# A change to a kernel

A Trainium2 kernel in raw Bass. Each change is traced through the code before it is run; then its result is given, and at the end why.

## The inputs

The reference program's inputs, by name, type and shape:

~~~text
x: float32 [2048, 64]
adj: int32 [2048, 2048]
L0_gnn_W: float32 [64, 64]
L0_gnn_a: float32 [128, 1]
L1_gnn_w_k: float32 [64, 8]
L1_gnn_w_q: float32 [64, 8]
L2_gnn_W: float32 [64, 64]
L2_gnn_a: float32 [128, 1]
L3_gnn_W: float32 [64, 64]
L3_gnn_a: float32 [128, 1]
~~~

## The kernel

This version passes the check below. Parts that the changes do not touch are left out, as marked.

~~~python
from contextlib import ExitStack
import concourse.bass as bass
from concourse import mybir
ALU = mybir.AluOpType
ACT = mybir.ActivationFunctionType
F32 = mybir.dt.float32
BF16 = mybir.dt.bfloat16
F16 = mybir.dt.float16
F8 = mybir.dt.float8e4
U8 = mybir.dt.uint8
AX_X = mybir.AxisListType.X
def graph_layers(nc, x_in, adj_in, weights_in, out, slopes):
    PART = 128
    F = 64
    N = x_in.shape[1] // F * PART
    NT = N // PART
    GT = 4
    NG = NT // GT
    GW = GT * PART
    FV = F + 1
    E = 8
    NL = 3
    LW = 2 * F + 2
    STACK = 9 * E
    STACKM = STACK + 3
    SCORE_SCALE = 1.0 / float(E) ** 0.5
    LN_EPS = 1e-5
    LENGTH_BOUND = float(F) ** 0.5 * 1.001
    BEHIND = 3
    HALF = F * 2
    VP = 2 * FV
    PART_SCALE = 2.0 ** 12
    LN_PART_SCALE = 12 * 0.6931471805599453
    ROUNDING = 2.0 ** -8
    HIDE = 2.0 ** 40
    with ExitStack() as ctx:
        def sb(name, shape, dt):
            return ctx.enter_context(nc.sbuf_tensor(name, shape, dt))
        def sem(name):
            return ctx.enter_context(nc.semaphore(name))
# ... lines 41 to 44 left out
        val = sb("val", [PART, 2, NT, FV], F32)
        wts = sb("wts", [F, NL * LW + 2 * E], F32)
# ... lines 47 to 56 left out
        xT = sb("xT", [PART, NG, GW], F32)
# ... lines 58 to 60 left out
        kT, qT = stackT[0:STACKM, 0], stackT[0:STACKM, 1]
        prob16 = prob[:, :, :, :].bitcast(F16).rearrange("p g t (a i) -> p g t a i", a=2)
        val16 = val[:, :, :, :].bitcast(F16)
# ... lines 64 to 77 left out
        stats = sb("stats", [PART, 2, GT, 6], F32)
        mv = sb("mv", [PART, 2, GT, 2], F32)
        v, rstd = (sb(n, [PART, 2, 2, GT], F32) for n in ("v", "rstd"))
        kq = sb("kq", [PART, 3, GT, 2 * E], F32)
        kq_part = sb("kq_part", [PART, 3, GT, 2 * E], BF16)
        k_stack = sb("k_stack", [PART, NT, STACKM], BF16)
        q_stack = y[:, :, :].bitcast(BF16)[:, :, 0:STACKM]
        mx = sb("mx", [PART, 3, NT], F32)
        psum = ctx.enter_context(nc.psum_tensor("psum", [PART, 8, 512], F32))
        TR, SRC, WH, MISC = 4, 5, 6, 7
        def acc(b):
            return psum[:, 2 + b % 2, 0:GT * FV].rearrange("p (t f) -> p t f", f=FV)
        def first_sums(q):
            return psum[:, q // 2, (q % 2) * VP:(q % 2) * VP + HALF + 1]
        def product_sums(k, q):
            return psum[:, k % 2, q * HALF:(q + 1) * HALF]
        def wh(b):
            return psum[:, b, 0:GT * (F + 2)].rearrange("p (t f) -> p t f", f=F + 2)
        def tiles(g):
            return slice(g * GT, (g + 1) * GT)
        def src_bank(k):
            return psum[:, (SRC, WH, TR, MISC)[k] if k < NG else SRC, :]
        def turn_bank(n):
            return psum[0:F, (TR, SRC, WH, MISC)[n] if n < NG else TR, :]
        SLOT = [0, 1, 0]
# ... lines 103 to 121 left out
        shift_ready = sem("shift_ready")
        tr_done = sem("tr_done")
        xT_ready = sem("xT_ready")
# ... lines 125 to 147 left out
        x_ready = sem("x_ready")
        hn_ready = sem("hn_ready")
        kq_done = sem("kq_done")
        kq_step = sem("kq_step")
        stacks_ready = sem("stacks_ready")
        stackT_done = sem("stackT_done")
        stackT_ready = sem("stackT_ready")
        parts_step = sem("parts_step")
# ... lines 156 to 166 left out
        mT_done = sem("mT_done")
        mT_ready = sem("mT_ready")
# ... lines 169 to 172 left out
        pa_ready = sem("pa_ready")
        va_done = sem("va_done")
        va_read = sem("va_read")
        rows_ready = sem("rows_ready")
        va_part = sem("va_part")
        va_ready = sem("va_ready")
        res_ready = sem("res_ready")
        def norm_at(layer, g):
            return layer * NG + g
        def turn_at(al, g):
            return {0: 0, "h": 1, 1: 2, 2: 3}[al] * NG + g
        LAYER = [0, 2, 3]
        TERM = [1.0, 0.5, 0.0, 1.0 / 6.0]
        block = ctx.enter_context(nc.Block())
        @block.sync
        def _(sp):
            sp.dma_start(x[:, :, :], x_in.rearrange("p (t f) -> p t f", f=F)).then_inc(x_loaded, 16)
            sp.dma_start(wts[:, :], weights_in).then_inc(w_loaded, 16)
            for g in range(NG):
                sp.wait_ge(x_ready, 3 * NG + g + 1)
                sp.dma_start(out[:, g * GT * F:(g + 1) * GT * F],
                             x[:, tiles(g), :].rearrange("p t f -> p (t f)")).then_inc(stored, 16)
            sp.wait_ge(stored, 16 * NG)
        def norm_pool(pool, layer, g):
            i = norm_at(layer, g)
            b = i % 2
            if layer == 0:
                pool.wait_ge(length_ready, 4 * (g + 1))
                pool.tensor_tensor(rstd[:, b], v[:, b], powers[:, 0:2, :], ALU.pow).then_inc(rstd_ready, 1)
            else:
                pool.wait_ge(mv_ready, i + 1)
                pool.tensor_scalar(v[:, b, 0, :], mv[:, b, :, 1], LN_EPS, None, ALU.add).then_inc(v_ready, 1)
                pool.wait_ge(v_ready, i + 1 - NG)
                pool.tensor_tensor(rstd[:, b, 0, :], v[:, b, 0, :], powers[:, 0, :], ALU.pow).then_inc(rstd_ready, 1)
        @block.gpsimd
        def _(pool):
            pool.memset(ident[:, :], 0.0).then_inc(zeroed, 1)
            for g in range(NG):
                for c in range(4):
                    pool.dma_start(adj[:, g, 4 * c:4 * c + 4, :],
                                   adj_in[g, :, 4 * c * GW:(4 * c + 4) * GW].rearrange("p (t i) -> p t i", i=GW),
                                   max_dma_last_dim=8192).then_inc(adj_loaded[4 * g + c], 16)
                    if g == 0 and c == 0:
                        pool.wait_ge(zeroed, 1)
                        pool.affine_select(out=ident[:, :], in_=ident[:, :], compare_op=ALU.not_equal, fill=1.0,
                                           base=0, pattern=[[-1, PART]], channel_multiplier=1).then_inc(ident_ready, 1)
            pool.wait_ge(wnorm_ready, 1)
            pool.tensor_tensor(w_norm2[:, 1:NL], w_norm[:, 1:NL], powers[:, 2, 0:NL - 1], ALU.pow).then_inc(wnorm_ready, 1)
            pool.wait_ge(wnorm_ready, 2)
            pool.tensor_scalar(shift[:, 1:NL, 0], w_norm2[:, 1:NL], LENGTH_BOUND, 1e-6, ALU.mult, ALU.add).then_inc(bound_ready, 1)
            for layer in range(4):
                for g in range(NG):
                    norm_pool(pool, layer, g)
        def turned_act(act, n, g):
            act.wait_ge(tr_done, n + 1)
            act.activation(xT[0:F, g, :], turn_bank(n), ACT.Copy).then_inc(xT_ready, 1)
        def weights_act(act, al, g):
            k = al * NG + g
            act.wait_ge(shift_ready, 3 * (al + 1))
            act.wait_ge(d_ready, k + 1)
            act.activation(b_col[:, al % 2, tiles(g)], d_col[:, tiles(g)], ACT.Exp, bias=shift[:, al, 2:3],
                           scale=1.0 - slopes[al]).then_inc(b_ready, 1)
            act.activation(val[:, SLOT[al], tiles(g), F], d_col[:, tiles(g)], ACT.Exp, bias=shift[:, al, 3:4],
                           scale=slopes[al]).then_inc(weight_ready, 1)
        def row_act(act, al, g):
            k = al * NG + g
            act.wait_ge(src_done, k + 1)
            act.activation(r_row[:, g, :], src_bank(k), ACT.Relu, bias=shift[:, al, 1:2],
                           scale=1.0 - slopes[al]).then_inc(relu_ready, 1)
            act.wait_ge(relu_ready, k + 1)
            act.activation(r_row[:, g, :], r_row[:, g, :], ACT.Exp, scale=-1.0).then_inc(r_ready, 1)
        def elu_act(act, al, g):
            k = al * NG + g
            act.wait_ge(h_ready, k + 1)
            act.activation(e[:, k % 2], h[:, k % 2], ACT.Relu, scale=-1.0).then_inc(neg_ready, 1)
            act.wait_ge(neg_ready, k + 1)
            act.activation(e[:, k % 2], e[:, k % 2], ACT.Exp, scale=-1.0).then_inc(e_ready, 1)
        def next_inputs_act(act, al, g):
            turned_act(act, turn_at(al, g), g)
            weights_act(act, al, g)
            row_act(act, al, g)
        def hide_act(act, g):
            act.wait_ge(p_ready, (g + 1) * NT)
            for c in range(4):
                t = slice(4 * c, 4 * c + 4)
                act.activation(hidden[:, g, t, :], adj[:, g, t, :], ACT.Copy, bias=-1.0, saturate=False).then_inc(hidden_ready, 1)
        def show_act(act, g):
            for c in range(4):
                t = slice(4 * c, 4 * c + 4)
                act.activation(adj[:, g, t, :], hidden[:, g, t, :], ACT.Copy, bias=1.0).then_inc(adj_back, 1)
        def sums_act(act, k):
            act.wait_ge(sums_done, k + 1)
            if k > 1:
                act.wait_ge(acc_done, k - 1)
            act.activation(sumsT[0:FV, k % 2, :], psum[0:FV, k % 2, :], ACT.Copy).then_inc(sumsT_ready, 1)
        def layer1_act(act):
            for g in range(NG):
                if g == NG - 1:
                    turned_act(act, turn_at("h", g), g)
                for which, dst in ((0, kT), (1, qT)):
                    act.wait_ge(stackT_done, 2 * g + which + 1)
                    act.activation(dst[0:STACKM, g, :], turned_stack(which), ACT.Copy).then_inc(stackT_ready, 1)
            for n in range(NT * 2):
                if not copied_by_act(n):
# ... lines 277 to 281 left out
                else:
                    to = max_stage[:, copies(n) % 2]
                    if copies(n) > 4:
                        act.wait_ge(rowmax_ready, nth_copied(copies(n) - 2) - 1)
                act.activation(to, max_pair(n), ACT.Copy).then_inc(max_copied, 1)
            for g in range(NG):
                act.wait_ge(mT_done, g + 1)
                act.activation(kT[0:STACKM, g, :], turned_stack(g % 2), ACT.Copy).then_inc(mT_ready, 1)
            for n in range(NG * NT // 2):
                act.wait_ge(scores_done, n + 1)
                if n > 2:
# ... lines 293 to 301 left out
        def max_pair(n):
            return psum[:, 2 * (n % 4):2 * (n % 4) + 2, :]
        def copied_by_act(n):
            return n % 4 != 3
        def copies(n):
            return n + 1 - (n + 1) // 4
        def nth_copied(i):
            return i - 1 + (i - 1) // 3
        def pair(n):
            return psum[:, 2 + 2 * (n % 3):4 + 2 * (n % 3), :]
        def attention(n):
            g, c = divmod(n, NT // 2)
            return prob16[:, g, 2 * c:2 * c + 2]
        def part_by_act(n):
            return n % 2 == 1
        def turned_stack(which):
            return psum[0:STACKM, [SRC, MISC][which], :].bitcast(BF16)[:, 0:GW]
        @block.scalar
        def _(act):
            act.wait_ge(consts_ready, 1)
            for g in range(NG):
                turned_act(act, turn_at(0, g), g)
            for g in range(NG):
                weights_act(act, 0, g)
            for g in range(NG):
                row_act(act, 0, g)
            for g in range(NG):
                sums_act(act, g)
                if g > 0:
                    turned_act(act, turn_at("h", g - 1), g - 1)
                elu_act(act, 0, g)
                if g < NG - 1:
                    hide_act(act, g)
            layer1_act(act)
            for al in range(1, NL):
                for g in range(NG):
                    sums_act(act, al * NG + g)
                    elu_act(act, al, g)
                    if al == 1:
                        next_inputs_act(act, 2, g)
        def block_dve(dve, al, g, jt):
            if jt == 0:
                dve.wait_ge(r_ready, al * NG + g + 1)
                if al > 0:
                    dve.wait_ge(adj_back, 4 * (g + 1))
                if al == 1:
                    dve.wait_ge(va_done, 3 * NG + g + 1)
                if al == 2:
                    dve.wait_ge(sums_done, NG + g + 1)
            if jt % GT == 0:
                dve.wait_ge(b_ready, al * NG + jt // GT + 1)
                if al == 0:
                    dve.wait_ge(adj_loaded[4 * g + jt // 4], 16)
            dve.scalar_tensor_tensor(out=prob[:, g, jt, :], in0=r_row[:, g, :], scalar=b_col[:, al % 2, jt:jt + 1],
                                     in1=adj[:, g, jt, :], op0=ALU.max, op1=ALU.mult).then_inc(p_ready, 1)
# ... lines 357 to 376 left out
        def layer_norm_dve(dve, layer, g, step):
            i = norm_at(layer, g)
            b = i % 2
            if step == 0:
                dve.wait_ge(y_ready, i + 1)
                for q in range(GT):
                    last = dve.bn_stats(stats[:, b, q, :], y[:, g * GT + q, :])
                last.then_inc(stats_ready, 1)
            if step == 1:
                dve.wait_ge(stats_ready, i + 1)
                for q in range(GT):
                    last = dve.bn_aggr(mv[:, b, q, :], stats[:, b, q, :])
                last.then_inc(mv_ready, 1)
                if layer == 0:
                    variance = mv[:, b, :, 1]
                    dve.wait_ge(mv_ready, i + 1)
                    dve.tensor_scalar(v[:, b, 0, :], variance, LN_EPS, None, ALU.add).then_inc(length_ready, 1)
                    dve.wait_ge(length_ready, 4 * g + 1)
                    dve.reciprocal(v[:, b, 1, :], v[:, b, 0, :]).then_inc(length_ready, 1)
                    dve.wait_ge(length_ready, 4 * g + 2)
                    dve.scalar_tensor_tensor(out=v[:, b, 1, :], in0=variance, scalar=float(F), in1=v[:, b, 1, :],
                                             op0=ALU.mult, op1=ALU.mult).then_inc(length_ready, 1)
                    dve.wait_ge(length_ready, 4 * g + 3)
                    dve.tensor_scalar(v[:, b, 1, :], v[:, b, 1, :], 1e-24, None, ALU.max).then_inc(length_ready, 1)
            if step == 2:
                dve.wait_ge(mv_ready, i + 1)
                dve.wait_ge(rstd_ready, i + 1)
                for q in range(GT):
                    last = dve.tensor_scalar(x[:, g * GT + q, :], y[:, g * GT + q, :], mv[:, b, q, 0:1],
                                             rstd[:, b, 0, q:q + 1], ALU.subtract, ALU.mult)
                last.then_inc(x_ready, 1)
        def unit_rows_dve(dve, g):
            dve.wait_ge(x_ready, g + 1)
            dve.tensor_tensor(y[:, tiles(g), :], x[:, tiles(g), :],
                              rstd[:, norm_at(0, g) % 2, 1, :].unsqueeze(2).to_broadcast([PART, GT, F]),
                              ALU.mult).then_inc(hn_ready, 1)
        def d_dve(dve, al, g):
            dve.wait_ge(wh_done, al * NG + g + 1)
            dve.tensor_copy(d_col[:, tiles(g)], wh(g if al == 0 else WH)[:, :, F + 1]).then_inc(d_ready, 1)
        def values_dve(dve, al, g):
            dve.wait_ge(weight_ready, al * NG + g + 1)
            v_g = val[:, SLOT[al], tiles(g), :]
            dve.tensor_tensor(v_g[:, :, 0:F], wh(g if al == 0 else WH)[:, :, 0:F],
                              v_g[:, :, F:F + 1].to_broadcast([PART, GT, F]), ALU.mult).then_inc(val_ready, 1)
        def split_rows_dve(dve, g):
            dve.wait_ge(hn_ready, g + 1)
            rows = y[:, tiles(g), :]
            v16 = val16[:, 1, tiles(g), :]
            dve.tensor_scalar(v16[:, :, 0:F], rows, PART_SCALE, None, ALU.mult).then_inc(parts_step, 1)
            dve.wait_ge(parts_step, 2 * g + 1)
            dve.scalar_tensor_tensor(out=v16[:, :, F:HALF], in0=rows, scalar=PART_SCALE, in1=v16[:, :, 0:F],
                                     op0=ALU.mult, op1=ALU.subtract).then_inc(parts_step, 1)
        def keys_dve(dve, g):
            src = psum[:, WH, 0:GT * 2 * E].rearrange("p (t f) -> p t f", f=2 * E)
            dve.wait_ge(kq_done, g + 1)
            n = 6 * g
            dve.tensor_copy(kq[:, 0], src).then_inc(kq_step, 1)
            for a in range(3):
                n += 1
                dve.wait_ge(kq_step, n)
                dve.tensor_copy(kq_part[:, a], kq[:, a]).then_inc(kq_step, 1)
                if a < 2:
                    n += 1
                    dve.wait_ge(kq_step, n)
                    dve.tensor_tensor(kq[:, a + 1], kq[:, a], kq_part[:, a], ALU.subtract).then_inc(kq_step, 1)
            dve.wait_ge(kq_step, n + 1)
            ks = k_stack[:, tiles(g), 0:STACK].rearrange("p t (a c e) -> p t a c e", a=3, c=3)
            qs = q_stack[:, tiles(g), 0:STACK].rearrange("p t (a c e) -> p t a c e", a=3, c=3)
            for a in range(3):
                dve.tensor_copy(ks[:, :, a, :, :], kq_part[:, a, :, 0:E].unsqueeze(2).to_broadcast([PART, GT, 3, E]))
                last = dve.tensor_copy(qs[:, :, :, a, :],
                                       kq_part[:, a, :, E:2 * E].unsqueeze(2).to_broadcast([PART, GT, 3, E]))
            last = dve.memset(q_stack[:, tiles(g), STACK:STACKM], 1.0)
            last.then_inc(stacks_ready, 1)
        BESIDE = {6: "elu0", 7: "elu1", 8: "elu2", 9: "elu3", 10: "norm0", 11: "norm1", 13: "norm2",
                  14: "unit", 15: "split", 19: "d", 20: "values", 22: "keys"}
        BESIDE_EARLY = {4: "elu0", 5: "elu1", 6: "elu2", 7: "elu3", 8: "norm0", 9: "norm1", 10: "norm2",
                        11: "d, values"}
        BESIDE_LAST = {1: "elu0", 2: "elu1", 3: "hide0, elu2", 4: "elu3", 5: "norm0", 7: "norm1", 8: "hide1",
                       9: "norm2", 10: "unit", 11: "hide2, split", 12: "hide3, keys"}
        def group_step_dve(dve, al, g, at):
            schedule = BESIDE if g < NG - 1 or al == 2 else BESIDE_LAST if al == 0 else BESIDE_EARLY
            for what in schedule.get(at, "").split(", "):
                step = int(what[-1]) if what[-1:].isdigit() else 0
                if what.startswith("elu"):
                    elu_dve(dve, al, g, step)
                if what.startswith("norm"):
                    layer_norm_dve(dve, LAYER[al], g, step)
                if what.startswith("hide"):
                    hide_dve(dve, step)
                if al == 0 and what == "unit":
                    unit_rows_dve(dve, g)
                if al == 0 and what == "split":
                    split_rows_dve(dve, g)
                if al == 0 and what == "keys":
                    keys_dve(dve, g)
                if al == 1 and what == "d":
                    d_dve(dve, 2, g)
                if al == 1 and what == "values":
                    values_dve(dve, 2, g)
        def hide_dve(dve, c):
            t = slice(4 * c, 4 * c + 4)
            dve.tensor_scalar(hidden[:, NG - 1, t, :], adj[:, NG - 1, t, :], -1.0, None, ALU.add,
                              saturate=False).then_inc(hidden_last, 1)
# ... lines 481 to 485 left out
                    if n >= (k + 1) * NT:
                        group_step_dve(dve, al, g, n - (k + 1) * NT)
        def product_dve(dve, n, g):
            k = n * NG + g
            b = k % 2
            rows = h[:, b]
            v16 = val16[:, n % 2, tiles(g), :]
            dve.wait_ge(va_done, k + 1)
            if n == 0:
                for c in range(2):
                    sums = psum[:, c, 0:2 * VP].rearrange("p (t f) -> p t f", f=VP)
                    dve.reciprocal(rinv[:, g * GT + 2 * c:g * GT + 2 * c + 2], sums[:, :, HALF])
                    last = dve.tensor_reduce(e[:, b, 2 * c:2 * c + 2, :], sums[:, :, 0:HALF].rearrange("p t (a f) -> p t f a", a=2),
                                             AX_X, ALU.add)
            else:
                last = dve.tensor_reduce(e[:, b], psum[:, b, :].rearrange("p (t a f) -> p t f a", t=GT, a=2), AX_X, ALU.add)
            last.then_inc(va_read, 1)
            dve.wait_ge(va_read, k + 1)
            dve.tensor_tensor(rows, e[:, b], rinv[:, tiles(g)].unsqueeze(2).to_broadcast([PART, GT, F]),
                              ALU.mult).then_inc(rows_ready, 1)
            dve.wait_ge(rows_ready, k + 1)
            if n < 3:
                dve.tensor_copy(v16[:, :, 0:F], rows).then_inc(va_part, 1)
                dve.wait_ge(va_part, k + 1)
                dve.tensor_tensor(v16[:, :, F:HALF], rows, v16[:, :, 0:F], ALU.subtract).then_inc(va_ready, 1)
            if n == 2:
                return
            before = x if n == 0 else y
            if n > 0:
                dve.wait_ge(res_ready, (NG if n == 3 else 0) + g + 1)
            dve.scalar_tensor_tensor(out=y[:, tiles(g), :], in0=rows, scalar=TERM[n] / PART_SCALE,
                                     in1=before[:, tiles(g), :], op0=ALU.mult,
                                     op1=ALU.add).then_inc(y_ready if n == 3 else res_ready, 1)
        def layer1_dve(dve):
# ... lines 520 to 553 left out
            for n in range(NG * NT // 2):
                g, c = divmod(n, NT // 2)
                to = attention(n)
                if part_by_act(n):
                    dve.wait_ge(part_act, n // 2 + 1)
                else:
                    dve.wait_ge(exp_done, n + 1)
                    dve.tensor_copy(to[:, :, 0, :], att_stage[n % 3]).then_inc(part_dve, 1)
                    dve.wait_ge(part_dve, n // 2 + 1)
                dve.tensor_tensor(to[:, :, 1, :], att_stage[n % 3], to[:, :, 0, :], ALU.subtract).then_inc(pa_ready, 1)
                if g > 0 and c == BEHIND - 1:
                    product_dve(dve, 0, g - 1)
            product_dve(dve, 0, NG - 1)
            for n in range(1, 4):
                for g in range(NG):
                    product_dve(dve, n, g)
                    if n == 3:
                        for step in range(3):
                            layer_norm_dve(dve, 1, g, step)
                        d_dve(dve, 1, g)
                        values_dve(dve, 1, g)
                        for jt in range(g * GT, (g + 1) * GT):
                            block_dve(dve, 1, 0, jt)
        @block.vector
        def _(dve):
            dve.memset(ones[:, :], 1.0)
# ... lines 580 to 626 left out
        def turn_pe(pe, n, src, g, given, count):
            pe.wait_ge(given, count)
            if n >= NG:
                pe.wait_ge(xT_ready, n)
            if n == NG:
                pe.wait_ge(relu_ready, NG)
            for q in range(GT):
                last = pe.transpose(turn_bank(n)[:, q * PART:(q + 1) * PART], src[:, g * GT + q, 0:F], ident[:, :])
            last.then_inc(tr_done, 1)
        def wh_pe(pe, al, g):
            k = al * NG + g
            pe.wait_ge(xT_ready, turn_at(al, g) + 1)
            if al > 0 and g > 0:
                pe.wait_ge(val_ready, k)
            for q in range(GT):
                last = pe.matmul(wh(g if al == 0 else WH)[:, q, :], xT[0:F, g, q * PART:(q + 1) * PART], w_ext[:, al, :],
                                 start=(q == 0), stop=(q == GT - 1), skip_group_check=True)
            last.then_inc(wh_done, 1)
        def src_pe(pe, al, g):
            k = al * NG + g
            if al == 0:
                pe.wait_ge(xT_ready, NG)
            else:
                pe.wait_ge(relu_ready, k)
            pe.matmul(src_bank(k), w_src[:, al, :], xT[0:F, g, :], start=True, stop=True).then_inc(src_done, 1)
        def group_pe(pe, al, g):
            if al == 0:
                turn_pe(pe, turn_at("h", g), y, g, hn_ready, g + 1)
                pe.wait_ge(xT_ready, turn_at("h", g) + 1)
                if g > 0:
                    pe.wait_ge(stacks_ready, g)
                for q in range(GT):
                    last = pe.matmul(psum[:, WH, q * 2 * E:(q + 1) * 2 * E], xT[0:F, g, q * PART:(q + 1) * PART],
                                     wts[:, NL * LW:NL * LW + 2 * E], start=(q == 0), stop=(q == GT - 1),
                                     skip_group_check=True)
                last.then_inc(kq_done, 1)
            if al == 1:
                turn_pe(pe, turn_at(2, g), x, g, x_ready, 2 * NG + g + 1)
                wh_pe(pe, 2, g)
                src_pe(pe, 2, g)
        def turn_back_pe(pe, k):
            pe.wait_ge(sumsT_ready, k + 1)
            if k > 1:
                pe.wait_ge(h_ready, k - 1)
            for q in range(GT):
                last = pe.transpose(acc(k)[:, q, :], sumsT[0:FV, k % 2, q * PART:(q + 1) * PART], ident[0:FV, 0:FV])
            last.then_inc(acc_done, 1)
        def group_sums_pe(pe, al, g):
            k = al * NG + g
            for jt in range(NT):
                pe.wait_ge(p_ready, k * NT + jt + 1)
                if jt % GT == 0:
                    pe.wait_ge(val_ready, al * NG + jt // GT + 1)
                if jt == 0 and al == 0:
                    pe.wait_ge(val_ready, NG)
                if jt == 0 and al == 1:
                    pe.wait_ge(va_read, 4 * NG)
                if jt == 0 and k > 1:
                    pe.wait_ge(sumsT_ready, k - 1)
                last = pe.matmul(psum[0:FV, k % 2, :], val[:, SLOT[al], jt, :], prob[:, g, jt, :],
                                 start=(jt == 0), stop=(jt == NT - 1))
                if jt == NT - 1:
                    last.then_inc(sums_done, 1)
                if jt == 1 and (g > 0 or al == 2):
                    turn_back_pe(pe, k - 1)
                if al == 0 and jt == 2 and g > 1:
                    group_pe(pe, 0, g - 2)
                if al == 1 and jt == 11 and g == 0:
                    inputs_pe(pe, 1, NG - 1)
                if al == 1 and jt == 14 and g > 0:
                    group_pe(pe, 1, g - 1)
                if al == 2 and jt == 11 and g == 0:
                    group_pe(pe, 1, NG - 1)
            if g == NG - 1 and al != 1:
                turn_back_pe(pe, k)
            if g == NG - 1 and al == 0:
                group_pe(pe, 0, NG - 2)
        def turn_stack_pe(pe, which, g, stack):
            for q in range(GT):
                last = pe.transpose(turned_stack(which)[:, q * PART:(q + 1) * PART], stack[:, g * GT + q, :], identb[:, :])
            return last
        def layer1_pe(pe):
            for g in range(NG):
                if g == NG - 1:
                    group_pe(pe, 0, g)
                pe.wait_ge(stacks_ready, g + 1)
                if g == 0:
                    pe.wait_ge(relu_ready, NG)
                for which, stack in ((0, k_stack), (1, q_stack)):
# ... lines 716 to 738 left out
                last.then_inc(rowmax_turned, 1)
            for g in range(NG):
                pe.wait_ge(m_step, 5)
                if g > 1:
                    pe.wait_ge(mT_ready, g - 1)
                turn_stack_pe(pe, g % 2, g, k_stack).then_inc(mT_done, 1)
            pe.wait_ge(mT_ready, NG)
            pairs = NT // 2
            for n in range(NG * pairs + BEHIND):
                if n < NG * pairs:
                    if n > 2:
                        pe.wait_ge(exp_done, n - 2)
                    for a in range(2):
                        last = scores_pe(pe, pair(n)[:, a, :], 2 * (n % pairs) + a, n // pairs, STACKM)
                    last.then_inc(scores_done, 1)
                if n >= BEHIND:
                    g, c = divmod(n - BEHIND, pairs)
                    pe.wait_ge(pa_ready, n - BEHIND + 1)
                    if c == 0 and g > 0:
                        pe.wait_ge(va_read, g)
                    for jt in (2 * c, 2 * c + 1):
                        for q in range(GT):
# ... lines 761 to 766 left out
            for n in range(1, 4):
                for g in range(NG):
                    k = n * NG + g
                    pe.wait_ge(va_read, max(k - 1, NG))
                    for q in range(GT):
                        for jt in range(NT):
                            if g == 0 and q == 0 and jt % GT == 0:
                                pe.wait_ge(va_ready, (n - 1) * NG + jt // GT + 1)
                            for a in range(2):
                                last = pe.matmul(product_sums(k, q), prob16[:, g, jt, a, q * PART:(q + 1) * PART],
                                                 val16[:, (n + 1) % 2, jt, 0:HALF], start=(q == 0 and jt == 0 and a == 0),
                                                 stop=(jt == NT - 1 and a == 1), skip_group_check=True)
                    last.then_inc(va_done, 1)
                    if n == 3 and g > 0:
                        inputs_pe(pe, 1, g - 1)
        def scores_pe(pe, to, jt, g, rows):
            pe.matmul(to, hide[:, :], hidden[:, g, jt, :], start=True, stop=False)
            return pe.matmul(to, qT[0:rows, jt // GT, (jt % GT) * PART:(jt % GT + 1) * PART], kT[0:rows, g, :],
                             start=False, stop=True)
        def inputs_pe(pe, al, g):
            turn_pe(pe, turn_at(al, g), x, g, x_ready, NG * (LAYER[al] - 1) + g + 1)
            wh_pe(pe, al, g)
            src_pe(pe, al, g)
        @block.tensor
        def _(pe):
            pe.wait_ge(ident_ready, 1)
            pe.wait_ge(x_loaded, 16)
            for g in range(NG):
                turn_pe(pe, turn_at(0, g), x, g, x_loaded, 16)
            pe.wait_ge(arep_ready, 1)
            pe.wait_ge(w_loaded, 16)
            for al in range(NL):
                last = pe.matmul(psum[0:F, al, 0:PART + 2], wts[:, al * LW + F:al * LW + 2 * F], a_rep[al],
                                 start=True, stop=True)
            last.then_inc(wa_done, 1)
            pe.wait_ge(wcopy_ready, 1)
            for g in range(NG):
                wh_pe(pe, 0, g)
            for g in range(NG - 1):
                src_pe(pe, 0, g)
            pe.wait_ge(wsq_ready, 1)
            pe.wait_ge(consts_ready, 1)
            pe.matmul(psum[:, MISC, 256:256 + NL - 1], ones[:, :], w_dst2[:, 1:NL], start=True, stop=True).then_inc(wnorm_done, 1)
            pe.wait_ge(dmax_part, 1)
            pe.wait_ge(wnorm_ready, 1)
            pe.transpose(psum[0:1, MISC, 0:PART], dmax[:, :], ident[:, :]).then_inc(dmax_turned, 1)
            pe.wait_ge(dmax_one, 1)
            pe.matmul(psum[:, MISC, 384:385], ones[0:1, :], dmax1[:, :], start=True, stop=True).then_inc(dmax_spread, 1)
            pe.wait_ge(dmax_ready, 1)
            src_pe(pe, 0, 3)
            for al in range(NL):
                for g in range(NG):
                    group_sums_pe(pe, al, g)
                if al == 0:
                    layer1_pe(pe)
def kernel(x, adj, L0_gnn_W, L0_gnn_a, L1_gnn_w_k, L1_gnn_w_q, L2_gnn_W, L2_gnn_a, L3_gnn_W, L3_gnn_a):
# ... lines 823 to 838 left out
    args = [nc.dram_tensor(name, a.shape, _mybir.dt.from_np(a.dtype), kind="ExternalInput").ap()
            for name, a in arrays.items()]
    out = nc.dram_tensor("out_rows", x_rows.shape, _mybir.dt.float32, kind="ExternalOutput").ap()
# ... lines 842 to 845 left out
~~~

## The check

Each version is built for the chip and then run in the instruction-level simulator with its race detector on. The run must end, and the outputs must be finite and agree with the reference within bounds. A version can fail by a data race, a semaphore race, a deadlock, NaN or inf, wrong values, a read of memory that it has not written, or a refusal by the build. The simulator fills memory that was never written with NaN and refuses most reads of bytes that still belong to an earlier tile.

## Change 1, to the kernel above

~~~diff
--- before.py
+++ after.py
@@ -78,6 +78,7 @@
         stats = sb("stats", [PART, 2, GT, 6], F32)
         mv = sb("mv", [PART, 2, GT, 2], F32)
         v, rstd = (sb(n, [PART, 2, 2, GT], F32) for n in ("v", "rstd"))
+        h_scaled = sb("h_scaled", [PART, GT, F], F32)
         kq = sb("kq", [PART, 3, GT, 2 * E], F32)
         kq_part = sb("kq_part", [PART, 3, GT, 2 * E], BF16)
         k_stack = sb("k_stack", [PART, NT, STACKM], BF16)
@@ -148,7 +149,10 @@
         x_ready = sem("x_ready")
         hn_ready = sem("hn_ready")
         kq_done = sem("kq_done")
+        kq_read = sem("kq_read")
         kq_step = sem("kq_step")
+        kq_last_step = sem("kq_last_step")
+        stacks_last = sem("stacks_last")
         stacks_ready = sem("stacks_ready")
         stackT_done = sem("stackT_done")
         stackT_ready = sem("stackT_ready")
@@ -204,6 +208,33 @@
                 pool.tensor_scalar(v[:, b, 0, :], mv[:, b, :, 1], LN_EPS, None, ALU.add).then_inc(v_ready, 1)
                 pool.wait_ge(v_ready, i + 1 - NG)
                 pool.tensor_tensor(rstd[:, b, 0, :], v[:, b, 0, :], powers[:, 0, :], ALU.pow).then_inc(rstd_ready, 1)
+        def split_rows(engine, g):
+            rows = y[:, tiles(g), :]
+            v16 = val16[:, 1, tiles(g), :]
+            scaled = h_scaled[:, :, :]
+            engine.wait_ge(hn_ready, g + 1)
+            engine.tensor_scalar(scaled, rows, PART_SCALE, None, ALU.mult).then_inc(parts_step, 1)
+            engine.wait_ge(parts_step, 3 * g + 1)
+            engine.tensor_copy(v16[:, :, 0:F], scaled).then_inc(parts_step, 1)
+            engine.wait_ge(parts_step, 3 * g + 2)
+            engine.tensor_tensor(v16[:, :, F:HALF], scaled, v16[:, :, 0:F], ALU.subtract).then_inc(parts_step, 1)
+        def keys(engine, g, step, n, ready):
+            for a in range(3):
+                if a > 0:
+                    engine.wait_ge(step, n)
+                engine.tensor_copy(kq_part[:, a], kq[:, a]).then_inc(step, 1)
+                n += 1
+                if a < 2:
+                    engine.wait_ge(step, n)
+                    engine.tensor_tensor(kq[:, a + 1], kq[:, a], kq_part[:, a], ALU.subtract).then_inc(step, 1)
+                    n += 1
+            engine.wait_ge(step, n)
+            ks = k_stack[:, tiles(g), 0:STACK].rearrange("p t (a c e) -> p t a c e", a=3, c=3)
+            qs = q_stack[:, tiles(g), 0:STACK].rearrange("p t (a c e) -> p t a c e", a=3, c=3)
+            for a in range(3):
+                engine.tensor_copy(ks[:, :, a, :, :], kq_part[:, a, :, 0:E].unsqueeze(2).to_broadcast([PART, GT, 3, E]))
+                engine.tensor_copy(qs[:, :, :, a, :], kq_part[:, a, :, E:2 * E].unsqueeze(2).to_broadcast([PART, GT, 3, E]))
+            engine.memset(q_stack[:, tiles(g), STACK:STACKM], 1.0).then_inc(ready, 1)
         @block.gpsimd
         def _(pool):
             pool.memset(ident[:, :], 0.0).then_inc(zeroed, 1)
@@ -220,7 +251,13 @@
             pool.tensor_tensor(w_norm2[:, 1:NL], w_norm[:, 1:NL], powers[:, 2, 0:NL - 1], ALU.pow).then_inc(wnorm_ready, 1)
             pool.wait_ge(wnorm_ready, 2)
             pool.tensor_scalar(shift[:, 1:NL, 0], w_norm2[:, 1:NL], LENGTH_BOUND, 1e-6, ALU.mult, ALU.add).then_inc(bound_ready, 1)
-            for layer in range(4):
+            for g in range(NG):
+                norm_pool(pool, 0, g)
+                split_rows(pool, g)
+                if g < NG - 1:
+                    pool.wait_ge(kq_read, g + 1)
+                    keys(pool, g, kq_step, 5 * g, stacks_ready)
+            for layer in range(1, 4):
                 for g in range(NG):
                     norm_pool(pool, layer, g)
         def turned_act(act, n, g):
@@ -236,6 +273,7 @@
                            scale=slopes[al]).then_inc(weight_ready, 1)
         def row_act(act, al, g):
             k = al * NG + g
+            act.wait_ge(shift_ready, 3 * al + 1)
             act.wait_ge(src_done, k + 1)
             act.activation(r_row[:, g, :], src_bank(k), ACT.Relu, bias=shift[:, al, 1:2],
                            scale=1.0 - slopes[al]).then_inc(relu_ready, 1)
@@ -251,6 +289,12 @@
             turned_act(act, turn_at(al, g), g)
             weights_act(act, al, g)
             row_act(act, al, g)
+        def keys_act(act, g):
+            act.wait_ge(kq_done, g + 1)
+            if g > 0:
+                act.wait_ge(stacks_ready, g)
+            act.activation(kq[:, 0], psum[:, WH, 0:GT * 2 * E].rearrange("p (t f) -> p t f", f=2 * E),
+                           ACT.Copy).then_inc(kq_read, 1)
         def hide_act(act, g):
             act.wait_ge(p_ready, (g + 1) * NT)
             for c in range(4):
@@ -269,6 +313,7 @@
             for g in range(NG):
                 if g == NG - 1:
                     turned_act(act, turn_at("h", g), g)
+                    keys_act(act, g)
                 for which, dst in ((0, kT), (1, qT)):
                     act.wait_ge(stackT_done, 2 * g + which + 1)
                     act.activation(dst[0:STACKM, g, :], turned_stack(which), ACT.Copy).then_inc(stackT_ready, 1)
@@ -286,7 +331,7 @@
                 act.activation(to, max_pair(n), ACT.Copy).then_inc(max_copied, 1)
             for g in range(NG):
                 act.wait_ge(mT_done, g + 1)
-                act.activation(kT[0:STACKM, g, :], turned_stack(g % 2), ACT.Copy).then_inc(mT_ready, 1)
+                act.activation(kT[0:STACKM, g, :], turned_stack(2 + g), ACT.Copy).then_inc(mT_ready, 1)
             for n in range(NG * NT // 2):
                 act.wait_ge(scores_done, n + 1)
                 if n > 2:
@@ -315,20 +360,23 @@
         def part_by_act(n):
             return n % 2 == 1
         def turned_stack(which):
-            return psum[0:STACKM, [SRC, MISC][which], :].bitcast(BF16)[:, 0:GW]
+            return psum[0:STACKM, (SRC, MISC, 6, 7, 0, 1)[which], :].bitcast(BF16)[:, 0:GW]
         @block.scalar
         def _(act):
             act.wait_ge(consts_ready, 1)
             for g in range(NG):
                 turned_act(act, turn_at(0, g), g)
+            row_act(act, 0, 0)
             for g in range(NG):
                 weights_act(act, 0, g)
-            for g in range(NG):
+            for g in range(1, NG):
                 row_act(act, 0, g)
             for g in range(NG):
+                if g > 0:
+                    turned_act(act, turn_at("h", g - 1), g - 1)
                 sums_act(act, g)
                 if g > 0:
-                    turned_act(act, turn_at("h", g - 1), g - 1)
+                    keys_act(act, g - 1)
                 elu_act(act, 0, g)
                 if g < NG - 1:
                     hide_act(act, g)
@@ -418,42 +466,12 @@
             v_g = val[:, SLOT[al], tiles(g), :]
             dve.tensor_tensor(v_g[:, :, 0:F], wh(g if al == 0 else WH)[:, :, 0:F],
                               v_g[:, :, F:F + 1].to_broadcast([PART, GT, F]), ALU.mult).then_inc(val_ready, 1)
-        def split_rows_dve(dve, g):
-            dve.wait_ge(hn_ready, g + 1)
-            rows = y[:, tiles(g), :]
-            v16 = val16[:, 1, tiles(g), :]
-            dve.tensor_scalar(v16[:, :, 0:F], rows, PART_SCALE, None, ALU.mult).then_inc(parts_step, 1)
-            dve.wait_ge(parts_step, 2 * g + 1)
-            dve.scalar_tensor_tensor(out=v16[:, :, F:HALF], in0=rows, scalar=PART_SCALE, in1=v16[:, :, 0:F],
-                                     op0=ALU.mult, op1=ALU.subtract).then_inc(parts_step, 1)
-        def keys_dve(dve, g):
-            src = psum[:, WH, 0:GT * 2 * E].rearrange("p (t f) -> p t f", f=2 * E)
-            dve.wait_ge(kq_done, g + 1)
-            n = 6 * g
-            dve.tensor_copy(kq[:, 0], src).then_inc(kq_step, 1)
-            for a in range(3):
-                n += 1
-                dve.wait_ge(kq_step, n)
-                dve.tensor_copy(kq_part[:, a], kq[:, a]).then_inc(kq_step, 1)
-                if a < 2:
-                    n += 1
-                    dve.wait_ge(kq_step, n)
-                    dve.tensor_tensor(kq[:, a + 1], kq[:, a], kq_part[:, a], ALU.subtract).then_inc(kq_step, 1)
-            dve.wait_ge(kq_step, n + 1)
-            ks = k_stack[:, tiles(g), 0:STACK].rearrange("p t (a c e) -> p t a c e", a=3, c=3)
-            qs = q_stack[:, tiles(g), 0:STACK].rearrange("p t (a c e) -> p t a c e", a=3, c=3)
-            for a in range(3):
-                dve.tensor_copy(ks[:, :, a, :, :], kq_part[:, a, :, 0:E].unsqueeze(2).to_broadcast([PART, GT, 3, E]))
-                last = dve.tensor_copy(qs[:, :, :, a, :],
-                                       kq_part[:, a, :, E:2 * E].unsqueeze(2).to_broadcast([PART, GT, 3, E]))
-            last = dve.memset(q_stack[:, tiles(g), STACK:STACKM], 1.0)
-            last.then_inc(stacks_ready, 1)
         BESIDE = {6: "elu0", 7: "elu1", 8: "elu2", 9: "elu3", 10: "norm0", 11: "norm1", 13: "norm2",
-                  14: "unit", 15: "split", 19: "d", 20: "values", 22: "keys"}
+                  14: "unit", 19: "d", 20: "values"}
         BESIDE_EARLY = {4: "elu0", 5: "elu1", 6: "elu2", 7: "elu3", 8: "norm0", 9: "norm1", 10: "norm2",
                         11: "d, values"}
         BESIDE_LAST = {1: "elu0", 2: "elu1", 3: "hide0, elu2", 4: "elu3", 5: "norm0", 7: "norm1", 8: "hide1",
-                       9: "norm2", 10: "unit", 11: "hide2, split", 12: "hide3, keys"}
+                       9: "norm2", 10: "unit", 11: "hide2", 12: "hide3, keys"}
         def group_step_dve(dve, al, g, at):
             schedule = BESIDE if g < NG - 1 or al == 2 else BESIDE_LAST if al == 0 else BESIDE_EARLY
             for what in schedule.get(at, "").split(", "):
@@ -466,10 +484,11 @@
                     hide_dve(dve, step)
                 if al == 0 and what == "unit":
                     unit_rows_dve(dve, g)
-                if al == 0 and what == "split":
-                    split_rows_dve(dve, g)
                 if al == 0 and what == "keys":
-                    keys_dve(dve, g)
+                    dve.wait_ge(kq_read, NG)
+                    dve.wait_ge(stacks_ready, NG - 1)
+                    dve.wait_ge(parts_step, 3 * (NG - 1) + 1)
+                    keys(dve, g, kq_last_step, 0, stacks_last)
                 if al == 1 and what == "d":
                     d_dve(dve, 2, g)
                 if al == 1 and what == "values":
@@ -486,10 +505,11 @@
                     if n >= (k + 1) * NT:
                         group_step_dve(dve, al, g, n - (k + 1) * NT)
         def product_dve(dve, n, g):
+            product_sums_dve(dve, n, g)
+            product_rows_dve(dve, n, g)
+        def product_sums_dve(dve, n, g):
             k = n * NG + g
             b = k % 2
-            rows = h[:, b]
-            v16 = val16[:, n % 2, tiles(g), :]
             dve.wait_ge(va_done, k + 1)
             if n == 0:
                 for c in range(2):
@@ -500,6 +520,11 @@
             else:
                 last = dve.tensor_reduce(e[:, b], psum[:, b, :].rearrange("p (t a f) -> p t f a", t=GT, a=2), AX_X, ALU.add)
             last.then_inc(va_read, 1)
+        def product_rows_dve(dve, n, g):
+            k = n * NG + g
+            b = k % 2
+            rows = h[:, b]
+            v16 = val16[:, n % 2, tiles(g), :]
             dve.wait_ge(va_read, k + 1)
             dve.tensor_tensor(rows, e[:, b], rinv[:, tiles(g)].unsqueeze(2).to_broadcast([PART, GT, F]),
                               ALU.mult).then_inc(rows_ready, 1)
@@ -554,6 +579,8 @@
             for n in range(NG * NT // 2):
                 g, c = divmod(n, NT // 2)
                 to = attention(n)
+                if g > 0 and c == BEHIND - 1:
+                    product_sums_dve(dve, 0, g - 1)
                 if part_by_act(n):
                     dve.wait_ge(part_act, n // 2 + 1)
                 else:
@@ -561,19 +588,25 @@
                     dve.tensor_copy(to[:, :, 0, :], att_stage[n % 3]).then_inc(part_dve, 1)
                     dve.wait_ge(part_dve, n // 2 + 1)
                 dve.tensor_tensor(to[:, :, 1, :], att_stage[n % 3], to[:, :, 0, :], ALU.subtract).then_inc(pa_ready, 1)
-                if g > 0 and c == BEHIND - 1:
-                    product_dve(dve, 0, g - 1)
+                if g > 0 and c == BEHIND + 1:
+                    product_rows_dve(dve, 0, g - 1)
             product_dve(dve, 0, NG - 1)
             for n in range(1, 4):
                 for g in range(NG):
                     product_dve(dve, n, g)
                     if n == 3:
-                        for step in range(3):
-                            layer_norm_dve(dve, 1, g, step)
+                        early = range((g - 1) * GT, g * GT) if g > 0 else ()
+                        layer_norm_dve(dve, 1, g, 0)
+                        layer_norm_dve(dve, 1, g, 1)
+                        for jt in early[:2]:
+                            block_dve(dve, 1, 0, jt)
+                        layer_norm_dve(dve, 1, g, 2)
+                        for jt in early[2:]:
+                            block_dve(dve, 1, 0, jt)
                         d_dve(dve, 1, g)
                         values_dve(dve, 1, g)
-                        for jt in range(g * GT, (g + 1) * GT):
-                            block_dve(dve, 1, 0, jt)
+            for jt in range((NG - 1) * GT, NT):
+                block_dve(dve, 1, 0, jt)
         @block.vector
         def _(dve):
             dve.memset(ones[:, :], 1.0)
@@ -649,21 +682,20 @@
             else:
                 pe.wait_ge(relu_ready, k)
             pe.matmul(src_bank(k), w_src[:, al, :], xT[0:F, g, :], start=True, stop=True).then_inc(src_done, 1)
-        def group_pe(pe, al, g):
-            if al == 0:
-                turn_pe(pe, turn_at("h", g), y, g, hn_ready, g + 1)
-                pe.wait_ge(xT_ready, turn_at("h", g) + 1)
-                if g > 0:
-                    pe.wait_ge(stacks_ready, g)
-                for q in range(GT):
-                    last = pe.matmul(psum[:, WH, q * 2 * E:(q + 1) * 2 * E], xT[0:F, g, q * PART:(q + 1) * PART],
-                                     wts[:, NL * LW:NL * LW + 2 * E], start=(q == 0), stop=(q == GT - 1),
-                                     skip_group_check=True)
-                last.then_inc(kq_done, 1)
-            if al == 1:
-                turn_pe(pe, turn_at(2, g), x, g, x_ready, 2 * NG + g + 1)
-                wh_pe(pe, 2, g)
-                src_pe(pe, 2, g)
+        def keys_pe(pe, g):
+            pe.wait_ge(xT_ready, turn_at("h", g) + 1)
+            if g > 0:
+                pe.wait_ge(kq_read, g)
+            for q in range(GT):
+                last = pe.matmul(psum[:, WH, q * 2 * E:(q + 1) * 2 * E], xT[0:F, g, q * PART:(q + 1) * PART],
+                                 wts[:, NL * LW:NL * LW + 2 * E], start=(q == 0), stop=(q == GT - 1),
+                                 skip_group_check=True)
+            last.then_inc(kq_done, 1)
+        def turn_rows_pe(pe, al, g):
+            turn_pe(pe, turn_at(al, g), x, g, x_ready, NG * LAYER[al - 1] + g + 1 if al == 2 else NG + g + 1)
+        def inputs_pe(pe, al, g):
+            wh_pe(pe, al, g)
+            src_pe(pe, al, g)
         def turn_back_pe(pe, k):
             pe.wait_ge(sumsT_ready, k + 1)
             if k > 1:
@@ -679,8 +711,8 @@
                     pe.wait_ge(val_ready, al * NG + jt // GT + 1)
                 if jt == 0 and al == 0:
                     pe.wait_ge(val_ready, NG)
-                if jt == 0 and al == 1:
-                    pe.wait_ge(va_read, 4 * NG)
+                if jt == 0 and al == 1 and g < 2:
+                    pe.wait_ge(va_read, 4 * NG - 1 + g)
                 if jt == 0 and k > 1:
                     pe.wait_ge(sumsT_ready, k - 1)
                 last = pe.matmul(psum[0:FV, k % 2, :], val[:, SLOT[al], jt, :], prob[:, g, jt, :],
@@ -689,18 +721,26 @@
                     last.then_inc(sums_done, 1)
                 if jt == 1 and (g > 0 or al == 2):
                     turn_back_pe(pe, k - 1)
-                if al == 0 and jt == 2 and g > 1:
-                    group_pe(pe, 0, g - 2)
-                if al == 1 and jt == 11 and g == 0:
+                if al == 0 and g > 0 and jt == 15:
+                    turn_pe(pe, turn_at("h", g - 1), y, g - 1, hn_ready, g)
+                if al == 0 and g > 1 and jt == 1:
+                    keys_pe(pe, g - 2)
+                if al == 1 and g == 0 and jt == 7:
+                    turn_rows_pe(pe, 1, NG - 1)
+                if al == 1 and g == 0 and jt == 9:
                     inputs_pe(pe, 1, NG - 1)
-                if al == 1 and jt == 14 and g > 0:
-                    group_pe(pe, 1, g - 1)
-                if al == 2 and jt == 11 and g == 0:
-                    group_pe(pe, 1, NG - 1)
+                if al == 1 and g > 0 and jt == 13:
+                    turn_rows_pe(pe, 2, g - 1)
+                if al == 1 and g > 0 and jt == 15:
+                    inputs_pe(pe, 2, g - 1)
+                if al == 2 and g == 0 and jt == 9:
+                    turn_rows_pe(pe, 2, NG - 1)
+                if al == 2 and g == 0 and jt == 11:
+                    inputs_pe(pe, 2, NG - 1)
             if g == NG - 1 and al != 1:
                 turn_back_pe(pe, k)
             if g == NG - 1 and al == 0:
-                group_pe(pe, 0, NG - 2)
+                keys_pe(pe, NG - 2)
         def turn_stack_pe(pe, which, g, stack):
             for q in range(GT):
                 last = pe.transpose(turned_stack(which)[:, q * PART:(q + 1) * PART], stack[:, g * GT + q, :], identb[:, :])
@@ -708,8 +748,11 @@
         def layer1_pe(pe):
             for g in range(NG):
                 if g == NG - 1:
-                    group_pe(pe, 0, g)
-                pe.wait_ge(stacks_ready, g + 1)
+                    turn_pe(pe, turn_at("h", g), y, g, hn_ready, g + 1)
+                    keys_pe(pe, g)
+                    pe.wait_ge(stacks_last, 1)
+                else:
+                    pe.wait_ge(stacks_ready, g + 1)
                 if g == 0:
                     pe.wait_ge(relu_ready, NG)
                 for which, stack in ((0, k_stack), (1, q_stack)):
@@ -739,13 +782,14 @@
                 last.then_inc(rowmax_turned, 1)
             for g in range(NG):
                 pe.wait_ge(m_step, 5)
-                if g > 1:
-                    pe.wait_ge(mT_ready, g - 1)
-                turn_stack_pe(pe, g % 2, g, k_stack).then_inc(mT_done, 1)
-            pe.wait_ge(mT_ready, NG)
+                turn_stack_pe(pe, 2 + g, g, k_stack).then_inc(mT_done, 1)
             pairs = NT // 2
             for n in range(NG * pairs + BEHIND):
                 if n < NG * pairs:
+                    if n % pairs == 0:
+                        pe.wait_ge(mT_ready, n // pairs + 1)
+                    if n == 2:
+                        pe.wait_ge(mT_ready, 2)
                     if n > 2:
                         pe.wait_ge(exp_done, n - 2)
                     for a in range(2):
@@ -753,6 +797,8 @@
                     last.then_inc(scores_done, 1)
                 if n >= BEHIND:
                     g, c = divmod(n - BEHIND, pairs)
+                    if n == BEHIND:
+                        pe.wait_ge(mT_ready, NG)
                     pe.wait_ge(pa_ready, n - BEHIND + 1)
                     if c == 0 and g > 0:
                         pe.wait_ge(va_read, g)
@@ -768,25 +814,23 @@
                 for g in range(NG):
                     k = n * NG + g
                     pe.wait_ge(va_read, max(k - 1, NG))
-                    for q in range(GT):
-                        for jt in range(NT):
-                            if g == 0 and q == 0 and jt % GT == 0:
-                                pe.wait_ge(va_ready, (n - 1) * NG + jt // GT + 1)
+                    for jt in range(NT):
+                        if g == 0 and jt % GT == 0:
+                            pe.wait_ge(va_ready, (n - 1) * NG + jt // GT + 1)
+                        for q in range(GT):
                             for a in range(2):
                                 last = pe.matmul(product_sums(k, q), prob16[:, g, jt, a, q * PART:(q + 1) * PART],
                                                  val16[:, (n + 1) % 2, jt, 0:HALF], start=(q == 0 and jt == 0 and a == 0),
                                                  stop=(jt == NT - 1 and a == 1), skip_group_check=True)
+                        if n == 3 and g > 0 and jt == 11:
+                            turn_rows_pe(pe, 1, g - 1)
+                        if n == 3 and g > 0 and jt == 14:
+                            inputs_pe(pe, 1, g - 1)
                     last.then_inc(va_done, 1)
-                    if n == 3 and g > 0:
-                        inputs_pe(pe, 1, g - 1)
         def scores_pe(pe, to, jt, g, rows):
             pe.matmul(to, hide[:, :], hidden[:, g, jt, :], start=True, stop=False)
             return pe.matmul(to, qT[0:rows, jt // GT, (jt % GT) * PART:(jt % GT + 1) * PART], kT[0:rows, g, :],
                              start=False, stop=True)
-        def inputs_pe(pe, al, g):
-            turn_pe(pe, turn_at(al, g), x, g, x_ready, NG * (LAYER[al] - 1) + g + 1)
-            wh_pe(pe, al, g)
-            src_pe(pe, al, g)
         @block.tensor
         def _(pe):
             pe.wait_ge(ident_ready, 1)
~~~

### Trace

**Step 1. Hunks in order.**
- `h_scaled`: new F32 buffer [128, 4, 64], 1 KiB per partition.
- New semaphores `kq_read`, `kq_last_step`, `stacks_last`.
- `split_rows` (three instructions, `parts_step` now 3 per group) and `keys` (5 steps) become generic.
- gpsimd: per layer-0 group, `norm_pool`, `split_rows`, then `keys` for g < 3.
- ACT: `row_act` gains a shift wait; `keys_act` copies bank 6 to `kq[:, 0]`; `mT` reads `turned_stack(2 + g)`, banks 6, 7, 0, 1; calls are reordered.
- DVE: split and keys leave, except keys for g = 3; `product_dve` is cut in two; layer-1 blocks start earlier.
- PE: `group_pe` is split; positions, `va_read`, `mT_ready` waits and the product loop order change.

**Step 2. `keys` counts.** For group g, n starts at 5g. The increments are copy, subtract, copy, subtract, copy: 5g+1 to 5g+5, and each wait names the latest one. The next group starts at 5(g+1). DVE uses `kq_last_step` from 0, so two engines never share a step counter. This closes.

**Step 3. `kq` and bank 6.** ACT writes `kq[:, 0]` after `kq_done` g+1 and `stacks_ready` g, so Pool has finished the previous group. PE rewrites bank 6 after `kq_read` g. DVE for g = 3 waits `kq_read` 4 and `stacks_ready` 3. Pool never touches PSUM; the Trainium skill's PSUM page forbids that, and ACT does the copy. Closed.

**Step 4. `q_stack` lies over `y`.** Does `keys` overwrite rows still needed? For g = 0..2 Pool's `kq_read` wait follows the PE transpose, and Pool's own `tensor_scalar` read `y` before its `parts_step` wait. For g = 3 DVE waits `parts_step` 3·3+1 = 10, the increment of that read of `y`. Closed for `y`.

**Step 5. Deadlock in layer 0.** Pool needs `kq_read` 1 before `norm_pool(0, 1)`. PE issues the h transpose of group 0 after jt = 15 of group 1, and `keys_pe(0)` after jt = 1 of group 2. ACT at g = 1 runs `turned_act`, `sums_act(1)`, `keys_act(0)`. The turn-back at jt = 1 needs `sumsT_ready` 2, which comes before `keys_act(0)`. DVE first needs `rstd_ready` 2 at norm2, step 13 of group 1, after blocks 32 and 33 are queued. No cycle. For g = 3, `turned_act(h, 2)` and `sums_act(3)` precede `keys_act(2)`, matching PE's turn, turn-back, `keys_pe(2)`. The last group goes through `layer1_act` in PE's order. No cycle.

**Step 6. Who orders the split of rows for its reader?** Pool writes `val16[:, 1, tiles(g), 0:F]` with `parts_step` 3g+2, and `F:HALF` with 3g+3. For g = 0, 1, 2 these precede Pool's `stacks_ready` g+1, which PE awaits. For g = 3 Pool runs no `keys`. The increments are 10 (the read of `y` into `h_scaled`), 11 (first half) and 12 (second half).
- DVE waits only for 10 before the last `keys`, so `stacks_last` carries nothing about 11 or 12. Pool itself waits 11 before the subtract, but nothing printed waits for 12.
- Pool's next signals are `norm_pool(pool, 1, 0)`: it waits `mv_ready` 5 and raises `v_ready` and `rstd_ready`. DVE raises `mv_ready` 5 and waits `rstd_ready` 5 only in `layer_norm_dve(dve, 1, 0, ...)`, after the n = 3 product of group 0.

**Step 7. The readers.** The first product (n = 0) takes its values from slot 1. Its matmul lines are left out, but the printed n = 1 line reads slot `(n + 1) % 2` = 0, which `product_dve(0, g)` writes as its `n % 2`, and slot 1 is where the split puts its parts. The printed waits before it are `mT_ready`, `pa_ready` and `va_read`. `pa_ready` comes from DVE, formerly the writer of the split, so it used to cover those bytes. With Pool as writer it no longer does. A second conflict is fully printed: `product_dve(dve, 1, 3)` writes `val16[:, 1, tiles(3)]` with no printed wait reaching 11 or 12. Parts of `layer1_pe` and `layer1_dve` are left out; an unchanged wait there sized for the old counter would reach only 2·NG = 8, short of 12.

**Step 8. Does elapsed time help?** Row maxima and many scores lie between, so the bytes would very likely be there and the values right. It is still no order: engines are independent and synchronise only through semaphores, as the Trainium skill's architecture page states. A race detector working from semaphores sees unordered write and read.

**Step 9. `mT` banks.** `m_step` 5 precedes all four transposes. Scores n = 0 and 1 use banks 2 to 5. n = 2 uses 6, 7 after `mT_ready` 2. Sums in banks 0, 1 start after `mT_ready` 4. Closed.

**Step 10. Split product.** At c = 2 DVE waits `va_done` g; PE produces it at n = 8g+2 from `pa_ready` 8g, already given. `e[:, b]` stays untouched until c = 4. Closed.

**Step 11. Product loop order.** Only the first matmul has `start`; it clears the bank's bits, so the other q columns overwrite first and add later, as the Trainium skill's PSUM page describes. Interleaved transposes and inputs go to banks 4, 5, 6, not 0 or 1. Closed.

**Step 12. Early layer-1 blocks.** For g = 1 the blocks need `r_ready` 5, whose `src_pe` was issued before `va_done` 14 on PE. For g = 3, blocks 8 to 11 precede `d_dve`, so PE can reach jt = 9 and issue the inputs. Group 0 of al = 1 uses bank 0 after `va_read` 15 (k = 14), group 1 uses bank 1 after 16. Closed.

**Step 13. `row_act(0, 0)`.** It waits `shift_ready` 1; which shift column comes first is in left-out lines, so this is not settled here.

**Step 14. Weighing.** The counters and banks elsewhere hold. The one uncovered handover is the last group's `val16` slot 1, moved from DVE to Pool while its consumers kept DVE-based ordering. It exists on every schedule and should be reported as a data race, with values probably right.

Verdict before the run: it fails with a data race (chance of passing: 22 in 100).

### Result

The version failed with a data race.

~~~text
RaceCondition: Single-core race (core 0)
READ(val) without proper synchronization with prior op WRITE(val) which is Pool instruction #76, but this READ is only synchronized with Pool instructions through #75.
Prior Instruction I-173 :  PL TensorCopy wait:S[parts_step]>=10 out=[dt.float16@val_set+3640:[[4160, 128], [130, 4], [1, 64]]] in=[dt.float32@h_scaled_set:[[256, 128], [1, 256]]]  update:S[parts_step]++1
Current Instruction I-2558 :  PE Matmult wait:S[pa_ready]>=7 out=[dt.float32@psum_set:[[4096, 128], [1, 129]]] in=[dt.float16@val_set+3640:[[4160, 128], [1, 129]], dt.float16@prob_set+12288:[[65536, 128], [1, 128]]] start_tensor_calc=False stop_tensor_calc=False tile_size=(128, 128) tile_position=(0, 0) 
~~~

## Trying a fix

Steps 6 and 7 found this. Offset 3640 is tile 12 of slot 1; the PE read waiting `pa_ready` 7 consumes it, while Pool's `TensorCopy`, waiting `parts_step` 10, raises the uncovered 11. PE needs `parts_step` 12, covering both halves; waiting before the first product also orders `product_dve(dve, 1, 3)` through `va_done`.

~~~diff
--- before.py
+++ after.py
@@ -800,4 +800,5 @@
                     if n == BEHIND:
                         pe.wait_ge(mT_ready, NG)
+                        pe.wait_ge(parts_step, 3 * NG)
                     pe.wait_ge(pa_ready, n - BEHIND + 1)
                     if c == 0 and g > 0:
~~~

Pool raises `parts_step` three times per group, so 12 is its last value and no increment stays uncounted. Pool reaches it after `hn_ready` 4 and `kq_read` 3, both independent of the first product, so no cycle arises. No memory is added. The remaining risk is a second fault in the later code that this race hid: the split product, the early layer-1 blocks or the bank handovers. Those orders hold when recounted, so passing is likely. Chance of passing: 85 in 100.

The patched version passed the check.

The run confirms that the race is gone and that no second fault stood behind it; the patched version was not run on a chip. The patch cures the fault: `parts_step` 12 is raised by the last subtract of the split. It orders a little more than the fault asks, since the products of tiles 0 to 11 now also wait for group 3's split; a wait at c = 6, before tile 12, would also do. No further place needs mending.

## Why change 1 failed

The deciding rule is that engines synchronise only through semaphores, as the Trainium skill's architecture page states. Before the change DVE did the split ahead of its keys and of `pa_ready`, so its later signals covered both halves for PE. The chip lacks the order too, so PE could take unfinished parts, though much work lies between.

The trace in hindsight. The forecast was right, by the right cause. Steps 6 and 7 decided it.

Step 7 inferred slot 1 for the first product because its matmul lines are left out; the printed offset confirms it. Its remark about an unseen wait was conditional; the message shows that no wait in the left-out lines covers #76 for this read.

Its second conflict, `product_dve(dve, 1, 3)` writing `val16[:, 1, tiles(3)]`, is absent from the patched version: DVE waits `va_done`, which PE raises after waiting for 12. Step 1 is wrong that the layer-1 blocks start earlier. In DVE's program order they move later: group g's four blocks used to follow `values_dve(dve, 1, g)` at once, and now come after the product of group g + 1, or after the loops for the last group. The verdict does not rest on this.

Step 13, open on left-out lines, is settled for the simulator by that pass, which also bears out the deadlock and bank checks of steps 5 and 9.

To carry over. When a multi-instruction write moves to another engine, check every group, the last separately, for a semaphore path from its final write to each reader; a wait on the first step's increment covers none of the later steps.
